# A change to a kernel

A Trainium2 kernel in Tile for eight cores. Each change is traced through the code before it is run; then its result is given, and at the end why.

## The kernel

This version passes the check below. Lines that stand in the diff are not repeated here, as marked.

~~~python
import math
import numpy as np
import concourse.bass as bass
import concourse.tile as tile
from concourse import mybir
from concourse.libnrt import (
    PhysicalAddress,
    get_dma_mask_from_physical,
    logical_to_physical_core_id,
)
_N_CORES = 8
BF = mybir.dt.bfloat16
F32 = mybir.dt.float32
ACT = mybir.ActivationFunctionType
ALU = mybir.AluOpType
# ... lines 16 to 22 stand in the diff
    a = np.abs(n)
    large = 8 + (a >= 12) * 1 + (a >= 16) * 1 + (a >= 23) * 1
    return ret + np.where(a < 8, a, large)
def _consts():
    import ml_dtypes
    eye = np.eye(128)
    cen = np.eye(128) - 1.0 / 128
    b = _buckets()
    R = np.zeros((128, 8, 32))
    L = np.zeros((128, 8, 32))
    for m in range(8):
        for jj in range(4):
            j = 4 * m + jj
            for i in range(32):
                R[jj * 32 + b[i, j], m, i] = 1
            L[jj * 32 : (jj + 1) * 32, m, j] = 1
# ... lines 39 to 379 stand in the diff
            for arm in tc.SwitchCoreId([mybir.EngineType.Pool, mybir.EngineType.SP], n=256):
                rank = arm.logical % 8
                node = arm.node_id_4
                root = logical_to_physical_core_id(arm.logical - rank, node, trn_type="TRN2")
                me = arm.pa.phys
                if rank == 0:
# ... lines 386 to 403 stand in the diff
                        cc.remote_dma(
                            land[:, c, rank, :],
                            obs[c][:].rearrange("p t d -> p (t d)"),
                            remote_sem=cc.sems[c],
                            pid=pa.pnc,
                            routing_id=pa.rid,
                            dma_engine_mask=get_dma_mask_from_physical(me, root),
                        )
~~~

## The check

Each version is built for the chip and then run in the instruction-level simulator with its race detector on. The run must end, and the outputs must be finite and agree with the reference within bounds. A version can fail by a data race, a semaphore race, a deadlock, NaN or inf, wrong values, a read of memory that it has not written, or a refusal by the build. The simulator fills memory that was never written with NaN and refuses most reads of bytes that still belong to an earlier tile. Tile gives a tile its slot at its first write; tiles of one tag take their slots in the order in which the code first writes them, while other ready work may be reordered; a deadlock over slots is found when the kernel is built.

## Change 1, to the kernel above

~~~diff
--- before.py
+++ after.py
@@ -16,7 +16,12 @@
 EPS = 1e-5
 G = 32
 def input_shard_spec():
-    return {"L0_attn_x": (("core_a", "core_b", "hbm"), None, None)}
+    w = ("core_a", "core_b", "hbm")
+    spec = {"L0_attn_x": (w, None, None)}
+    for k in ("w1", "w2", "h1", "h2"):
+        spec["L0_ffn_%s_w" % k] = (w, None)
+        spec["L0_ffn_%s_s" % k] = (w,)
+    return spec
 def _buckets():
     n = -(np.arange(G)[None, :] - np.arange(G)[:, None])
     ret = (n < 0) * 16
@@ -39,341 +44,371 @@
     return np.concatenate(
         [eye, cen, R.reshape(128, 256), L.reshape(128, 256)], axis=1
     ).astype(ml_dtypes.bfloat16)
-ROWS = [
-    ("L0_attn_ln_g", 1),
-    ("L0_attn_ln_b", 1),
-    ("L0_attn_b_qk", 1),
-    ("L0_attn_os_gamma", 4),
-    ("L0_attn_os_beta", 4),
-    ("L0_attn_b_out", 1),
-    ("L0_ffn_w1_s", 4),
-    ("L0_ffn_w2_s", 4),
-    ("L0_ffn_h1_s", 4),
-    ("L0_ffn_h2_s", 4),
-    ("L0_ffn_w3_s", 1),
-]
+K1, C1 = 0.703952253, 2.38924456
+MAGIC = 0x5F1FFFF9
 def kernel(tc: tile.TileContext, ins: dict, outs: list) -> None:
     nc = tc.nc
     P = 128
     out = outs[0]
     cst = nc.inline_tensor(_consts(), name="cst")
+    V, S, T, GP = nc.vector, nc.scalar, nc.tensor, nc.gpsimd
     from contextlib import ExitStack
     with ExitStack() as es:
         cp = es.enter_context(tc.tile_pool(name="const", bufs=1))
         wk = es.enter_context(tc.tile_pool(name="work", bufs=2))
-        ps_w = es.enter_context(tc.psum_pool(name="psw", bufs=1))
-        ps_m = es.enter_context(tc.psum_pool(name="psm", bufs=3))
-        ps_l = es.enter_context(tc.psum_pool(name="psl", bufs=2))
-        x = cp.tile([P, 4, P], BF, name="x")
-        nc.sync.dma_start(
-            out=x[:], in_=ins["L0_attn_x"][:, :, :].flatten_outer_dims().rearrange("(t p) d -> p t d", p=P)
-        )
+        ps = es.enter_context(tc.psum_pool(name="ps", bufs=4))
+        pl = es.enter_context(tc.psum_pool(name="pl", bufs=2))
+        def bank(dt=F32, name="b"):
+            return ps.tile([P, 512 if dt == F32 else 1024], dt, name=name, tag="m")
+        x = cp.tile([P, 2, 2, P], BF, name="x")
+        xsrc = ins["L0_attn_x"][:, :, :].rearrange("c (p t) d -> c p t d", t=2)
+        rows = cp.tile([16, P], BF, name="rows")
+        rows2 = cp.tile([5, P], BF, name="rows2")
         cs = cp.tile([P, 768], BF, name="cs")
+        eye, cen = cs[:, 0:128], cs[:, 128:256]
+        wqk = cp.tile([P, P], BF, name="wqk")
+        wh = cp.tile([P, 512], BF, name="wh")
+        bh = cp.tile([1, 512], BF, name="bh")
+        wo = cp.tile([P, 2, P], BF, name="wo")
+        w12 = cp.tile([P, P], BF, name="w12")
+        h12 = cp.tile([P, 512], BF, name="h12")
+        s12 = cp.tile([P, 2], BF, name="s12")
+        w3 = cp.tile([P, 512], BF, name="w3")
+        def vec(name):
+            a = ins[name]
+            return a[:, :] if len(a.shape) == 2 else a[:].rearrange("(k d) -> k d", d=P)
+        LNG, LNB, BQK, GA, BE = 0, 1, 2, 3, 7
+        BO, S3, EMB = 0, 1, 2
+        nc.sync.dma_start(out=x[:, 0], in_=xsrc[0])
+        nc.scalar.dma_start(out=rows[LNG : LNG + 1, :], in_=vec("L0_attn_ln_g"))
+        nc.sync.dma_start(out=rows[LNB : LNB + 1, :], in_=vec("L0_attn_ln_b"))
         nc.scalar.dma_start(out=cs[:], in_=cst[:, :])
-        eye, cen = cs[:, 0:128], cs[:, 128:256]
-        nrow = sum(k for _, k in ROWS) + 1
-        rows = cp.tile([nrow, P], BF, name="rows")
-        at = {}
-        o = 0
-        for name, k in ROWS:
-            src = ins[name]
-            src = src[:, :] if len(src.shape) == 2 else src[:].rearrange("(k d) -> k d", d=P)
-            nc.gpsimd.dma_start(out=rows[o : o + k, :], in_=src)
-            at[name] = o
-            o += k
+        nc.sync.dma_start(out=x[:, 1], in_=xsrc[1])
+        nc.sync.dma_start(out=wqk[:], in_=ins["L0_attn_W_qk"][:, :])
+        nc.sync.dma_start(out=wh[:], in_=ins["L0_attn_W_h"][:, :])
+        for q, k in ((0, "w1"), (1, "w2")):
+            nc.sync.dma_start(out=w12[64 * q : 64 * q + 64, :], in_=ins["L0_ffn_%s_w" % k][:, :])
+        for q, k in ((0, "h1"), (1, "h2")):
+            nc.sync.dma_start(out=h12[64 * q : 64 * q + 64, :], in_=ins["L0_ffn_%s_w" % k][:, :])
+        nc.sync.dma_start(out=wo[:], in_=ins["L0_attn_W_out"][:, :].rearrange("(k p) d -> p k d", p=P))
+        nc.sync.dma_start(out=w3[:], in_=ins["L0_ffn_w3_w"][:, :])
+        GP.dma_start(out=rows[BQK : BQK + 1, :], in_=vec("L0_attn_b_qk"))
+        GP.dma_start(out=rows[GA : GA + 4, :], in_=vec("L0_attn_os_gamma"))
+        GP.dma_start(out=rows[BE : BE + 4, :], in_=vec("L0_attn_os_beta"))
+        nc.scalar.dma_start(out=bh[:], in_=ins["L0_attn_b_h"][:].rearrange("(o d) -> o d", o=1))
+        for c, (a, b) in enumerate((("w1", "w2"), ("h1", "h2"))):
+            for q, k in ((0, a), (1, b)):
+                (GP if c else nc.scalar).dma_start(
+                    out=s12[64 * q : 64 * q + 64, c : c + 1],
+                    in_=ins["L0_ffn_%s_s" % k][:].rearrange("(d o) -> d o", o=1),
+                )
+        GP.dma_start(out=rows2[BO : BO + 1, :], in_=vec("L0_attn_b_out"))
+        GP.dma_start(out=rows2[S3 : S3 + 1, :], in_=vec("L0_ffn_w3_s"))
+        emb = ins["L0_attn_rel_emb"][:, :].rearrange("b o -> o b")
         for q in range(4):
-            nc.gpsimd.dma_start(
-                out=rows[o : o + 1, 32 * q : 32 * q + 32],
-                in_=ins["L0_attn_rel_emb"][:, :].rearrange("b o -> o b"),
+            nc.sync.dma_start(out=rows2[EMB : EMB + 1, 32 * q : 32 * q + 32], in_=emb)
+        ones = cp.tile([1, 256], BF, name="ones")
+        V.memset(ones[:], 1.0)
+        biasT = cp.tile([P, P], BF, name="biasT")
+        V.memset(biasT[:], -1e30)
+        warm = cp.tile([1, 1], BF, name="warm")
+        S.activation(warm[:], ones[:, 0:1], ACT.Silu)
+        def rsqrt(v, tag):
+            shp = list(v.shape)
+            y0 = wk.tile(shp, F32, name="y0" + tag)
+            t = wk.tile(shp, F32, name="t" + tag)
+            w = wk.tile(shp, F32, name="w" + tag)
+            r = wk.tile(shp, F32, name="r" + tag)
+            V.tensor_scalar(
+                y0[:].bitcast(mybir.dt.int32), v[:].bitcast(mybir.dt.int32), -0.5, float(MAGIC), ALU.mult, ALU.add
             )
-        at["emb"] = o
-        wh = cp.tile([P, 512], BF, name="wh")
-        nc.sync.dma_start(out=wh[:], in_=ins["L0_attn_W_h"][:, :])
-        wqk = cp.tile([P, P], BF, name="wqk")
-        nc.sync.dma_start(out=wqk[:], in_=ins["L0_attn_W_qk"][:, :])
-        bh = cp.tile([1, 512], BF, name="bh")
-        nc.scalar.dma_start(out=bh[:], in_=ins["L0_attn_b_h"][:].rearrange("(o d) -> o d", o=1))
-        wo = cp.tile([P, 2, P], BF, name="wo")
-        nc.scalar.dma_start(out=wo[:], in_=ins["L0_attn_W_out"][:, :].rearrange("(k p) d -> p k d", p=P))
-        w1 = cp.tile([P, 4, P], BF, name="w1")
-        nc.sync.dma_start(out=w1[:], in_=ins["L0_ffn_w1_w"][:, :].rearrange("(k p) d -> p k d", p=P))
-        w2 = cp.tile([P, 4, P], BF, name="w2")
-        nc.scalar.dma_start(out=w2[:], in_=ins["L0_ffn_w2_w"][:, :].rearrange("(k p) d -> p k d", p=P))
-        h1 = cp.tile([P, 4, 512], BF, name="h1")
-        nc.sync.dma_start(out=h1[:], in_=ins["L0_ffn_h1_w"][:, :].rearrange("(k p) d -> p k d", p=P))
-        h2 = cp.tile([P, 4, 512], BF, name="h2")
-        nc.sync.dma_start(out=h2[:], in_=ins["L0_ffn_h2_w"][:, :].rearrange("(k p) d -> p k d", p=P))
-        w3 = cp.tile([P, 512], BF, name="w3")
-        nc.scalar.dma_start(out=w3[:], in_=ins["L0_ffn_w3_w"][:, :])
-        ones = cp.tile([1, 256], BF, name="ones")
-        nc.vector.memset(ones[:], 1.0)
-        mhalf = cp.tile([P, 4], F32, name="mhalf")
-        nc.vector.memset(mhalf[:], -0.5)
-        biasT = cp.tile([P, P], BF, name="biasT")
-        nc.gpsimd.memset(biasT[:], -1e30)
-        rp = ps_w.tile([P, 64], BF, name="rp", tag="w")
-        nc.tensor.transpose(rp[:, :nrow], rows[:, :], cs[:nrow, :nrow])
-        cols = cp.tile([P, nrow], F32, name="cols")
-        nc.vector.tensor_copy(cols[:], rp[:, :nrow])
-        def col(name, k=0):
-            return cols[:, at[name] + k : at[name] + k + 1]
-        ga, be = at["L0_attn_os_gamma"], at["L0_attn_os_beta"]
-        hc = cp.tile([P, 2, 4], F32, name="hc")
-        for h, sc in ((0, 1.0 / G), (1, 1.0 / 256)):
-            for w, base in ((0, ga), (1, be)):
-                nc.gpsimd.tensor_scalar(
-                    hc[:, w, h : h + 1], cols[:, base + h : base + h + 1], sc, None, ALU.mult
-                )
-        for w, base in ((0, ga), (1, be)):
-            nc.gpsimd.tensor_copy(hc[:, w, 2:4], cols[:, base + 2 : base + 4])
-        re = cp.tile([P, 8, 32], BF, name="re")
-        nc.gpsimd.tensor_scalar(
-            re[:], cs[:, 256:512].rearrange("p (m i) -> p m i", m=8), col("emb"), None, ALU.mult
-        )
-        bp = ps_w.tile([P, 32], F32, name="bp", tag="w")
-        for m in range(8):
-            nc.tensor.matmul(
-                bp[:32, :],
-                lhsT=cs[:, 512 + 32 * m : 544 + 32 * m],
-                rhs=re[:, m, :],
-                start=(m == 0),
-                stop=(m == 7),
-            )
-        for q in range(4):
-            nc.vector.tensor_scalar(
-                biasT[32 * q : 32 * q + 32, 32 * q : 32 * q + 32],
-                bp[:32, :],
-                math.sqrt(128.0),
-                None,
-                ALU.mult,
-            )
-        wos = cp.tile([P, 2], F32, name="wos")
-        nc.vector.tensor_reduce(wos[:], wo[:], mybir.AxisListType.X, ALU.add)
-        nc.vector.tensor_scalar(wos[:], wos[:], 1.0 / P, None, ALU.mult)
-        woc = cp.tile([P, 2, P], BF, name="woc")
-        for k in range(2):
-            nc.vector.tensor_scalar(woc[:, k, :], wo[:, k, :], wos[:, k : k + 1], None, ALU.subtract)
-        bob = cp.tile([P, 1], BF, name="bob")
-        nc.vector.tensor_copy(bob[:], col("L0_attn_b_out"))
-        bop = ps_w.tile([P, P], F32, name="bop", tag="w")
-        nc.tensor.matmul(bop[:1, :], lhsT=bob[:], rhs=cen, start=True, stop=True)
-        bor = cp.tile([1, 2, P], BF, name="bor")
-        for k in range(2):
-            nc.vector.tensor_copy(bor[:, k, :], bop[:1, :])
-        w1T = cp.tile([P, 4, P], BF, name="w1T")
-        w2T = cp.tile([P, 4, P], BF, name="w2T")
-        h1T = cp.tile([P, 4, 512], BF, name="h1T")
-        h2T = cp.tile([P, 4, 512], BF, name="h2T")
-        w3T = cp.tile([P, 4, P], BF, name="w3T")
-        w1c = cp.tile([P, 4, P], BF, name="w1c")
-        w2c = cp.tile([P, 4, P], BF, name="w2c")
-        h1c = cp.tile([P, 4, 512], BF, name="h1c")
-        h2c = cp.tile([P, 4, 512], BF, name="h2c")
-        for dst, src, nm in ((w1c, w1, "w1"), (w2c, w2, "w2"), (h1c, h1, "h1"), (h2c, h2, "h2")):
-            for k in range(4):
-                nc.gpsimd.tensor_scalar(
-                    dst[:, k, :], src[:, k, :], col("L0_ffn_%s_s" % nm, k), None, ALU.mult
-                )
-        tog = [0]
-        def evac(dst, src):
-            tog[0] ^= 1
-            if tog[0]:
-                nc.vector.tensor_copy(dst, src)
-            else:
-                nc.scalar.activation(dst, src, ACT.Copy)
-        tp = ps_w.tile([P, 2, 4, P], BF, name="tp", tag="w")
-        for w, src in ((0, w1c), (1, w2c)):
-            for k in range(4):
-                nc.tensor.transpose(tp[:, w, k, :], src[:, k, :], eye)
-        nc.vector.tensor_copy(w1T[:], tp[:, 0])
-        nc.vector.tensor_copy(w2T[:], tp[:, 1])
-        for dst, src in ((h1T, h1c), (h2T, h2c)):
-            for i2 in range(2):
-                tp = ps_w.tile([P, 2, 4, P], BF, name="tp", tag="w")
-                for ii in range(2):
-                    for k in range(4):
-                        i = 2 * i2 + ii
-                        nc.tensor.transpose(
-                            tp[:, ii, k, :], src[:, k, 128 * i : 128 * i + 128], eye
-                        )
-                evac(dst[:, 2 * i2 : 2 * i2 + 2, :], tp[:].rearrange("p a k o -> p a (k o)"))
-        c3 = cp.tile([P, P], BF, name="c3")
-        nc.vector.tensor_scalar(c3[:], cen, col("L0_ffn_w3_s"), None, ALU.mult)
-        wp = ps_w.tile([P, 4, P], F32, name="wp", tag="w")
-        for k in range(4):
-            nc.tensor.matmul(
-                wp[:, k, :], lhsT=w3[:, 128 * k : 128 * k + 128], rhs=c3[:], start=True, stop=True
-            )
-        evac(w3T[:], wp[:])
-        obs = []
-        for c in range(2):
-            xt = x[:, 2 * c : 2 * c + 2, :]
+            V.tensor_tensor(t[:], v[:], y0[:], ALU.mult)
+            V.tensor_tensor(t[:], t[:], y0[:], ALU.mult)
+            V.scalar_tensor_tensor(w[:], t[:], -C1, y0[:], ALU.add, ALU.mult)
+            V.tensor_tensor(t[:], v[:], w[:], ALU.mult)
+            V.scalar_tensor_tensor(t[:], t[:], 0.5 * K1 ** 3, w[:], ALU.mult, ALU.mult)
+            V.scalar_tensor_tensor(r[:], t[:], -1.5 * K1, w[:], ALU.add, ALU.mult)
+            return r
+        st_ = {}
+        def ln0(c):
+            d = st_[c] = {}
+            xt = x[:, c]
             st = wk.tile([P, 2, 6], F32, name="st")
             mv = wk.tile([P, 2, 2], F32, name="mv")
             for t in range(2):
-                nc.vector.bn_stats(st[:, t, :], xt[:, t, :])
-                nc.vector.bn_aggr(mv[:, t, :], st[:, t, :])
+                V.bn_stats(st[:, t, :], xt[:, t, :])
+                V.bn_aggr(mv[:, t, :], st[:, t, :])
             va = wk.tile([P, 4], F32, name="va")
-            nc.vector.tensor_scalar(va[:, 0:2], mv[:, :, 1], EPS, None, ALU.add)
-            nc.vector.tensor_scalar(va[:, 2:4], mv[:, :, 1], 1.0 + EPS, EPS * EPS, ALU.mult, ALU.add)
-            rr = wk.tile([P, 4], F32, name="rr")
-            nc.gpsimd.tensor_tensor(rr[:], va[:], mhalf[:], ALU.pow)
+            V.tensor_scalar(va[:, 2:4], mv[:, :, 1], 1.0 + EPS, EPS * EPS, ALU.mult, ALU.add)
+            V.tensor_scalar(va[:, 0:2], mv[:, :, 1], EPS, None, ALU.add)
+            rr = rsqrt(va, "0")
             n = wk.tile([P, 2, P], BF, name="n")
             xp = wk.tile([P, 2, P], BF, name="xp")
-            xc = wk.tile([P, 2, P], F32, name="xc")
-            for t in range(2):
-                nc.vector.tensor_scalar(
+            np_ = bank(BF, "np_")[:, 0:256].rearrange("p (t q) -> p t q", t=2)
+            for t in range(2):
+                V.tensor_scalar(
                     n[:, t, :], xt[:, t, :], mv[:, t, 0:1], rr[:, 2 + t : 3 + t], ALU.subtract, ALU.mult
                 )
-            for t in range(2):
-                nc.vector.tensor_scalar(
+                T.transpose(np_[:, t, :], n[:, t, :], eye)
+            for t in range(2):
+                GP.tensor_scalar(
                     xp[:, t, :], xt[:, t, :], mv[:, t, 0:1], rr[:, t : t + 1], ALU.subtract, ALU.mult
                 )
-                nc.gpsimd.tensor_scalar(xc[:, t, :], xt[:, t, :], mv[:, t, 0:1], None, ALU.subtract)
-            np_ = ps_m.tile([P, 2, P], BF, name="np_", tag="m")
-            for t in range(2):
-                nc.tensor.transpose(np_[:, t, :], n[:, t, :], eye)
+            d.update(mv=mv, xp=xp, np_=np_)
+        def nt(c):
+            d = st_[c]
             nT = wk.tile([P, 256], BF, name="nT")
-            nc.vector.tensor_scalar(
-                nT[:], np_[:].rearrange("p t q -> p (t q)"), col("L0_attn_ln_g"), col("L0_attn_ln_b"),
+            V.tensor_scalar(
+                nT[:].rearrange("p (q t) -> p t q", t=2), d["np_"], cols[:, LNG : LNG + 1], cols[:, LNB : LNB + 1],
                 ALU.mult, ALU.add,
             )
-            qp = ps_m.tile([P, 256], F32, name="qp", tag="m")
-            nc.tensor.matmul(qp[:], lhsT=wqk[:], rhs=nT[:], start=True, stop=True)
+            d["nT"] = nT
+        def proj(c):
+            d = st_[c]
+            nT = d["nT"]
+            qp = bank(F32, "qp")[:, 0:256]
+            T.matmul(qp, lhsT=wqk[:], rhs=nT[:], start=True, stop=True)
             qk = wk.tile([P, 256], BF, name="qk")
-            nc.scalar.activation(qk[:], qp[:], ACT.Silu, bias=col("L0_attn_b_qk"))
-            hd = wk.tile([P, 4, 256], BF, name="hd")
-            for h in (0, 2, 1, 3):
-                nc.vector.tensor_scalar(
-                    hd[:, h, :], qk[:], hc[:, 0, h : h + 1], hc[:, 1, h : h + 1], ALU.mult, ALU.add
-                )
-            vp = ps_m.tile([P, 2, 256], F32, name="vp", tag="m")
-            for t in range(2):
-                nc.tensor.matmul(vp[:, t, :], lhsT=ones[:, :128], rhs=bh[:, 0:256], start=True, stop=False)
-                nc.tensor.matmul(
-                    vp[:, t, :], lhsT=nT[:, 128 * t : 128 * t + 128], rhs=wh[:, 0:256], start=False, stop=True
-                )
+            S.activation(qk[:], qp, ACT.Silu, bias=cols[:, BQK : BQK + 1])
+            vp = bank(F32, "vp")[:].rearrange("p (t e) -> p t e", t=2)
+            for t in range(2):
+                T.matmul(vp[:, t, :], lhsT=ones[:, :128], rhs=bh[:, 0:256], start=True, stop=False)
+                T.matmul(vp[:, t, :], lhsT=nT[:, 128 * t : 128 * t + 128], rhs=wh[:, 0:256], start=False, stop=True)
             v = wk.tile([P, 2, 256], BF, name="v")
-            nc.scalar.activation(v[:], vp[:], ACT.Silu)
-            gp = ps_m.tile([P, 2, 256], F32, name="gp", tag="m")
+            S.activation(v[:], vp, ACT.Silu)
+            gp = bank(F32, "gp")[:].rearrange("p (t e) -> p t e", t=2)
             for e in range(2):
                 es_ = slice(256 + 128 * e, 384 + 128 * e)
-                nc.tensor.matmul(gp[:, e, :], lhsT=bh[:, es_], rhs=ones[:], start=True, stop=False)
-                nc.tensor.matmul(gp[:, e, :], lhsT=wh[:, es_], rhs=nT[:], start=False, stop=True)
+                T.matmul(gp[:, e, :], lhsT=bh[:, es_], rhs=ones[:], start=True, stop=False)
+                T.matmul(gp[:, e, :], lhsT=wh[:, es_], rhs=nT[:], start=False, stop=True)
             gate = wk.tile([P, 2, 256], BF, name="gate")
-            nc.scalar.activation(gate[:], gp[:], ACT.Silu)
-            sp = ps_m.tile([P, 2, P], F32, name="sp", tag="m")
+            S.activation(gate[:], gp, ACT.Silu)
+            hd = wk.tile([P, 4, 256], BF, name="hd")
+            for h in (3, 1, 2, 0):
+                V.tensor_scalar(
+                    hd[:, h, :], qk[:], hc[:, 0, h : h + 1], hc[:, 1, h : h + 1], ALU.mult, ALU.add
+                )
+            d.update(v=v, gate=gate, hd=hd)
+        def scores(c):
+            d = st_[c]
+            hd = d["hd"]
+            lp = bank(F32, "lp")[:].rearrange("p (t e) -> p t e", t=2)
+            for t in range(2):
+                T.matmul(lp[:, t, :], lhsT=hd[:, 3, 128 * t : 128 * t + 128], rhs=hd[:, 1, :], start=True, stop=True)
+            sl = wk.tile([P, 2, 256], BF, name="sl")
+            S.activation(sl[:], lp, ACT.Copy)
+            sp = bank(F32, "sp")[:, 0:256].rearrange("p (t e) -> p t e", t=2)
             for t in range(2):
                 ts_ = slice(128 * t, 128 * t + 128)
-                nc.tensor.matmul(sp[:, t, :], lhsT=eye, rhs=biasT[:], start=True, stop=False)
-                nc.tensor.matmul(sp[:, t, :], lhsT=hd[:, 2, ts_], rhs=hd[:, 0, ts_], start=False, stop=True)
+                T.matmul(sp[:, t, :], lhsT=eye, rhs=biasT[:], start=True, stop=False)
+                T.matmul(sp[:, t, :], lhsT=hd[:, 2, ts_], rhs=hd[:, 0, ts_], start=False, stop=True)
             rl = wk.tile([P, 2, P], BF, name="rl")
-            nc.scalar.activation(rl[:], sp[:], ACT.Relu)
+            S.activation(rl[:], sp, ACT.Relu)
             at_ = wk.tile([P, 2, P], BF, name="at_")
-            nc.vector.tensor_tensor(at_[:], rl[:], rl[:], ALU.mult)
-            lp = ps_m.tile([P, 2, 256], F32, name="lp", tag="m")
-            for t in range(2):
-                nc.tensor.matmul(
-                    lp[:, t, :], lhsT=hd[:, 3, 128 * t : 128 * t + 128], rhs=hd[:, 1, :], start=True, stop=True
-                )
-            sl = wk.tile([P, 2, 256], BF, name="sl")
-            nc.vector.tensor_copy(sl[:], lp[:])
-            op = ps_m.tile([P, 2, 256], F32, name="op", tag="m")
+            V.tensor_tensor(at_[:], rl[:], rl[:], ALU.mult)
+            d.update(sl=sl, at=at_)
+        def attn(c):
+            d = st_[c]
+            v, sl, at_ = d["v"], d["sl"], d["at"]
+            op = bank(F32, "op")[:].rearrange("p (t e) -> p t e", t=2)
             for e in range(2):
                 es_ = slice(128 * e, 128 * e + 128)
                 for t in range(2):
-                    nc.tensor.matmul(
-                        op[:, e, :], lhsT=v[:, t, es_], rhs=sl[:, t, :], start=(t == 0), stop=False
-                    )
+                    T.matmul(op[:, e, :], lhsT=v[:, t, es_], rhs=sl[:, t, :], start=(t == 0), stop=False)
                 for t in range(2):
                     ts_ = slice(128 * t, 128 * t + 128)
-                    nc.tensor.matmul(
-                        op[:, e, ts_], lhsT=v[:, t, es_], rhs=at_[:, t, :], start=False, stop=(t == 1)
+                    T.matmul(op[:, e, ts_], lhsT=v[:, t, es_], rhs=at_[:, t, :], start=False, stop=(t == 1))
+            gT = wk.tile([P, 2, 256], BF, name="gT")
+            V.tensor_tensor(gT[:], op, d["gate"][:], ALU.mult)
+            yp = bank(F32, "yp")[:, 0:256]
+            T.matmul(yp, lhsT=eye, rhs=d["xp"][:].rearrange("p t d -> p (t d)"), start=True, stop=False)
+            T.matmul(yp, lhsT=ones[:, :128], rhs=bor[:].rearrange("p t d -> p (t d)"), start=False, stop=False)
+            yp = yp.rearrange("p (t d) -> p t d", t=2)
+            gv = gT[:].rearrange("p e (q t) -> p e t q", t=2)
+            for t in range(2):
+                for e in range(2):
+                    T.matmul(
+                        yp[:, t, :], lhsT=gv[:, e, t, :], rhs=woc[:, e, :], start=False, stop=(t == 1 and e == 1)
                     )
-            gT = wk.tile([P, 2, 256], BF, name="gT")
-            nc.vector.tensor_tensor(gT[:], op[:], gate[:], ALU.mult)
-            yp = ps_m.tile([P, 2, P], F32, name="yp", tag="m")
-            nc.tensor.matmul(
-                yp[:].rearrange("p t d -> p (t d)"), lhsT=eye, rhs=xp[:].rearrange("p t d -> p (t d)"),
-                start=True, stop=False,
-            )
-            nc.tensor.matmul(
-                yp[:].rearrange("p t d -> p (t d)"), lhsT=ones[:, :128], rhs=bor[:].rearrange("p t d -> p (t d)"),
-                start=False, stop=False,
-            )
-            for t in range(2):
-                for e in range(2):
-                    nc.tensor.matmul(
-                        yp[:, t, :], lhsT=gT[:, e, 128 * t : 128 * t + 128], rhs=woc[:, e, :],
-                        start=False, stop=(t == 1 and e == 1),
-                    )
-            def rms(src, tag):
-                sq = wk.tile([P, 2, P], BF, name="sq" + tag)
-                ss = wk.tile([P, 2], F32, name="ss" + tag)
-                for t in range(2):
-                    nc.scalar.activation(sq[:, t, :], src[:, t, :], ACT.Square, accum_out=ss[:, t : t + 1])
-                vv = wk.tile([P, 2], F32, name="vv" + tag)
-                nc.gpsimd.tensor_scalar(vv[:], ss[:], 1.0 / P, EPS, ALU.mult, ALU.add)
-                r = wk.tile([P, 2], F32, name="r" + tag)
-                nc.gpsimd.tensor_tensor(r[:], vv[:], mhalf[:, 0:2], ALU.pow)
-                return r
+            d["yp"] = yp
+        RS = 1.0 / math.sqrt(P)
+        def rms(src, tag, bias=None):
+            sq = wk.tile([P, 2, P], BF, name="sq" + tag)
+            ss = wk.tile([P, 2], F32, name="ss" + tag)
+            for t in range(2):
+                kw = {"bias": bias[:, t : t + 1]} if bias is not None else {}
+                S.activation(sq[:, t, :], src[:, t, :], ACT.Square, scale=RS, accum_out=ss[:, t : t + 1], **kw)
+            vv = wk.tile([P, 2], F32, name="vv" + tag)
+            V.tensor_scalar(vv[:], ss[:], EPS, None, ALU.add)
+            return rsqrt(vv, tag)
+        def mid(c):
+            d = st_[c]
+            yp, mv = d["yp"], d["mv"]
+            nm = wk.tile([P, 2], F32, name="nm")
+            V.tensor_scalar(nm[:], mv[:, :, 0], -RS, None, ALU.mult)
             r1 = rms(yp, "1")
             x1 = wk.tile([P, 2, P], F32, name="x1")
             for t in range(2):
-                nc.vector.scalar_tensor_tensor(
-                    x1[:, t, :], yp[:, t, :], r1[:, t : t + 1], xc[:, t, :], ALU.mult, ALU.add
-                )
-            r2 = rms(x1, "2")
+                V.scalar_tensor_tensor(x1[:, t, :], yp[:, t, :], r1[:, t : t + 1], x[:, c, t, :], ALU.mult, ALU.add)
+            r2 = rms(x1, "2", nm)
             z = wk.tile([P, 2, P], BF, name="z")
-            x1m = wk.tile([P, 2, P], F32, name="x1m")
-            for t in range(2):
-                nc.vector.tensor_scalar(z[:, t, :], x1[:, t, :], r2[:, t : t + 1], None, ALU.mult)
-                nc.gpsimd.tensor_scalar(x1m[:, t, :], x1[:, t, :], mv[:, t, 0:1], None, ALU.add)
-            zp = ps_m.tile([P, 2, P], BF, name="zp", tag="m")
-            for t in range(2):
-                nc.tensor.transpose(zp[:, t, :], z[:, t, :], eye)
+            zp = bank(BF, "zp")[:, 0:256]
+            for t in range(2):
+                V.tensor_scalar(
+                    z[:, t, :], x1[:, t, :], mv[:, t, 0:1], r2[:, t : t + 1], ALU.subtract, ALU.mult
+                )
+                T.transpose(zp[:, 128 * t : 128 * t + 128], z[:, t, :], eye)
             zT = wk.tile([P, 256], BF, name="zT")
-            nc.vector.tensor_copy(zT[:], zp[:].rearrange("p t q -> p (t q)"))
-            ap_ = ps_l.tile([P, 4, 256], F32, name="ap_", tag="l")
-            bp_ = ps_l.tile([P, 4, 256], F32, name="bp_", tag="l")
-            for k in range(4):
-                nc.tensor.matmul(ap_[:, k, :], lhsT=w1T[:, k, :], rhs=zT[:], start=True, stop=True)
-            for k in range(4):
-                nc.tensor.matmul(bp_[:, k, :], lhsT=w2T[:, k, :], rhs=zT[:], start=True, stop=True)
+            V.tensor_copy(zT[:], zp)
+            d.update(x1=x1, zT=zT)
+        def wslice(off, k):
+            return every[:, 2 * k : 2 * k + 2, off : off + 64]
+        def glu(c):
+            d = st_[c]
+            zT = d["zT"]
             sa = wk.tile([P, 4, 256], BF, name="sa")
             u0 = wk.tile([P, 4, 256], BF, name="u0")
+            ap_ = pl.tile([P, 4, 256], F32, name="ap_", tag="l")
+            bp_ = pl.tile([P, 4, 256], F32, name="bp_", tag="l")
+            for k2 in range(0, 4, 2):
+                for k in (k2, k2 + 1):
+                    T.matmul(ap_[:, k, :], lhsT=wslice(0, k), rhs=zT[:], start=True, stop=True)
+                for k in (k2, k2 + 1):
+                    T.matmul(bp_[:, k, :], lhsT=wslice(64, k), rhs=zT[:], start=True, stop=True)
             for k in range(0, 4, 2):
-                nc.scalar.activation(sa[:, k : k + 2, :], ap_[:, k : k + 2, :], ACT.Silu)
-                nc.vector.tensor_tensor(u0[:, k : k + 2, :], bp_[:, k : k + 2, :], sa[:, k : k + 2, :], ALU.mult)
-            prev = u0
-            for li, wT in enumerate((h1T, h2T)):
-                hp = ps_l.tile([P, 4, 256], F32, name="hp", tag="l")
-                u = wk.tile([P, 4, 256], BF, name="u%d" % (li + 1))
-                for k in range(4):
+                S.activation(sa[:, k : k + 2, :], ap_[:, k : k + 2, :], ACT.Silu)
+                V.tensor_tensor(u0[:, k : k + 2, :], bp_[:, k : k + 2, :], sa[:, k : k + 2, :], ALU.mult)
+            d["u"] = u0
+        def hid(c, li):
+            d = st_[c]
+            prev = d["u"]
+            hp = pl.tile([P, 4, 256], F32, name="hp", tag="l")
+            u = wk.tile([P, 4, 256], BF, name="u%d" % (li + 1))
+            for k2 in range(0, 4, 2):
+                for k in (k2, k2 + 1):
                     for i in range(4):
-                        nc.tensor.matmul(
-                            hp[:, k, :], lhsT=wT[:, i, 128 * k : 128 * k + 128], rhs=prev[:, i, :],
+                        T.matmul(
+                            hp[:, k, :], lhsT=wslice(128 + 256 * li + 64 * i, k), rhs=prev[:, i, :],
                             start=(i == 0), stop=(i == 3),
                         )
-                for k in range(0, 4, 2):
-                    nc.scalar.activation(u[:, k : k + 2, :], hp[:, k : k + 2, :], ACT.Gelu)
-                prev = u
-            fp = ps_m.tile([P, 2, P], F32, name="fp", tag="m")
+                S.activation(u[:, k2 : k2 + 2, :], hp[:, k2 : k2 + 2, :], ACT.Gelu)
+            d["u"] = u
+        def last(c):
+            d = st_[c]
+            prev = d["u"]
+            fp = bank(F32, "fp")[:, 0:256].rearrange("p (t d) -> p t d", t=2)
             for t in range(2):
                 for i in range(4):
-                    nc.tensor.matmul(
+                    T.matmul(
                         fp[:, t, :], lhsT=prev[:, i, 128 * t : 128 * t + 128], rhs=w3T[:, i, :],
                         start=(i == 0), stop=(i == 3),
                     )
             r3 = rms(fp, "3")
             ob = cp.tile([P, 2, P], BF, name="ob%d" % c)
             for t in range(2):
-                nc.vector.scalar_tensor_tensor(
-                    ob[:, t, :], fp[:, t, :], r3[:, t : t + 1], x1m[:, t, :], ALU.mult, ALU.add
-                )
-            obs.append(ob)
+                V.scalar_tensor_tensor(
+                    ob[:, t, :], fp[:, t, :], r3[:, t : t + 1], d["x1"][:, t, :], ALU.mult, ALU.add
+                )
+            d["ob"] = ob
+        ln0(0)
+        rp = bank(BF, "rp")[:, 0:16]
+        T.transpose(rp[:, :11], rows[:11, :], cs[:11, :11])
+        cols = cp.tile([P, 16], F32, name="cols")
+        V.tensor_copy(cols[:, :11], rp[:, :11])
+        hc = cp.tile([P, 2, 4], F32, name="hc")
+        for w, base in ((0, GA), (1, BE)):
+            V.tensor_scalar(hc[:, w, 0:1], cols[:, base : base + 1], 1.0 / G, None, ALU.mult)
+            V.tensor_scalar(hc[:, w, 1:2], cols[:, base + 1 : base + 2], 1.0 / 256, None, ALU.mult)
+            V.tensor_copy(hc[:, w, 2:4], cols[:, base + 2 : base + 4])
+        nt(0)
+        proj(0)
+        ln0(1)
+        rp2 = bank(BF, "rp2")[:, 0:16]
+        T.transpose(rp2[:, :3], rows2[:3, :], cs[:3, :3])
+        cols2 = cp.tile([P, 4], F32, name="cols2")
+        V.tensor_copy(cols2[:, :3], rp2[:, :3])
+        re = cp.tile([P, 8, 32], BF, name="re")
+        V.tensor_scalar(
+            re[:], cs[:, 256:512].rearrange("p (m i) -> p m i", m=8), cols2[:, EMB : EMB + 1], None, ALU.mult
+        )
+        bp = bank(F32, "bp")[:, 0:32]
+        for m in range(8):
+            T.matmul(
+                bp[:32, :], lhsT=cs[:, 512 + 32 * m : 544 + 32 * m], rhs=re[:, m, :], start=(m == 0), stop=(m == 7)
+            )
+        for q in range(4):
+            V.tensor_scalar(
+                biasT[32 * q : 32 * q + 32, 32 * q : 32 * q + 32], bp[:32, :], math.sqrt(128.0), None, ALU.mult
+            )
+        sf = cp.tile([P, 2], F32, name="sf")
+        V.tensor_copy(sf[:], s12[:])
+        w12s = cp.tile([P, P], BF, name="w12s")
+        V.tensor_scalar(w12s[:], w12[:], sf[:, 0:1], None, ALU.mult)
+        h12s = cp.tile([P, 512], BF, name="h12s")
+        V.tensor_scalar(h12s[:], h12[:], sf[:, 1:2], None, ALU.mult)
+        wt = bank(BF, "wt")[:, 0:640]
+        T.transpose(wt[:, 0:128], w12s[:], eye)
+        for i in range(4):
+            T.transpose(wt[:, 128 + 128 * i : 256 + 128 * i], h12s[:, 128 * i : 128 * i + 128], eye)
+        mine = cp.tile([P, 640], BF, name="mine")
+        V.tensor_copy(mine[:, 0:128], wt[:, 0:128])
+        V.tensor_copy(
+            mine[:, 128:640].rearrange("p (h i o) -> p h i o", h=2, i=4),
+            wt[:, 128:640].rearrange("p (i h o) -> p h i o", h=2, i=4),
+        )
+        every = cp.tile([P, 8, 640], BF, name="every")
+        with tc.collective(replica_groups=[list(range(8))], shared_outs=[every[:]], sems=3) as cc:
+            cuts = ((0, 128), (128, 384), (384, 640))
+            incs = []
+            for i, (a, b) in enumerate(cuts):
+                incs.append(
+                    cc.remote_dma_broadcast_einops(
+                        every[:, :, a:b], mine[:, a:b], remote_sem=cc.sems[i], repeat="R p f -> S p R f"
+                    )
+                )
+            for i, (a, b) in enumerate(cuts):
+                cc.wait_inc(cc.sems[i], incs[i], acquire=[every[:, :, a:b]])
+        scores(0)
+        nt(1)
+        proj(1)
+        wos = cp.tile([P, 2], F32, name="wos")
+        V.tensor_reduce(wos[:], wo[:], mybir.AxisListType.X, ALU.add)
+        V.tensor_scalar(wos[:], wos[:], 1.0 / P, None, ALU.mult)
+        woc = cp.tile([P, 2, P], BF, name="woc")
+        for k in range(2):
+            V.tensor_scalar(woc[:, k, :], wo[:, k, :], wos[:, k : k + 1], None, ALU.subtract)
+        bob = cp.tile([P, 1], BF, name="bob")
+        V.tensor_copy(bob[:], cols2[:, BO : BO + 1])
+        bop = bank(F32, "bop")[:, 0:128]
+        T.matmul(bop[:1, :], lhsT=bob[:], rhs=cen, start=True, stop=True)
+        bor = cp.tile([1, 2, P], BF, name="bor")
+        for k in range(2):
+            V.tensor_copy(bor[:, k, :], bop[:1, :])
+        c3 = cp.tile([P, P], BF, name="c3")
+        w3T = cp.tile([P, 4, P], BF, name="w3T")
+        def w3prep():
+            V.tensor_scalar(c3[:], cen, cols2[:, S3 : S3 + 1], None, ALU.mult)
+            wp = bank(F32, "wp")[:].rearrange("p (k o) -> p k o", k=4)
+            for k in range(4):
+                T.matmul(wp[:, k, :], lhsT=w3[:, 128 * k : 128 * k + 128], rhs=c3[:], start=True, stop=True)
+            S.activation(w3T[:], wp, ACT.Copy)
+        attn(0)
+        mid(0)
+        scores(1)
+        glu(0)
+        attn(1)
+        w3prep()
+        mid(1)
+        glu(1)
+        hid(0, 0)
+        hid(1, 0)
+        hid(0, 1)
+        hid(1, 1)
+        last(0)
+        last(1)
+        obs = [st_[0]["ob"], st_[1]["ob"]]
         land = cp.tile([P, 2, 8, 256], BF, name="land")
-        orow = out[:, :, :].flatten_outer_dims().rearrange("(r c t p) d -> c p r t d", r=8, c=2, t=2)
+        orow = out[:, :, :].rearrange("(r c) (p t) d -> c p r (t d)", c=2, t=2)
         with tc.collective(
             replica_groups=[list(range(8))], shared_outs=[land[:]], sems=2
         ) as cc:
@@ -386,18 +421,14 @@
                     cc.wait_entry_barrier(synchronizes=[land[:]])
                     for c in range(2):
                         nc.sync.dma_start(
-                            out=orow[c][:, 0], in_=obs[c][:]
+                            out=orow[c][:, 0], in_=obs[c][:].rearrange("p t d -> p (t d)")
                         )
                         inc = 0
                         for r in range(1, 8):
                             ph = logical_to_physical_core_id(arm.logical + r, node, trn_type="TRN2")
                             inc += bin(get_dma_mask_from_physical(ph, root)).count("1")
                         cc.wait_inc(cc.sems[c], inc, acquire=[land[:, c]])
-                        for t in range(2):
-                            nc.sync.dma_start(
-                                out=orow[c][:, 1:8, t],
-                                in_=land[:, c, 1:8, 128 * t : 128 * t + 128],
-                            )
+                        nc.sync.dma_start(out=orow[c][:, 1:8], in_=land[:, c, 1:8, :])
                 else:
                     pa = PhysicalAddress.from_phys(root, node_id=node)
                     for c in range(2):
~~~

### Trace

1. Hunks in order.
   - `input_shard_spec`: shards w1, w2, h1, h2 weights and scales over the eight cores.
   - Setup: `ps` (tag "m", 4 bufs), `pl` (tag "l", 2 bufs); x as [P,2,2,P]; `rows`/`rows2`; shard tiles `w12`, `h12`, `s12`; loads spread over three queues.
   - `rsqrt` replaces Pool `pow`; the chunk body splits into stages `ln0` to `last`.
   - New collective with 3 semaphores gathers `mine` [P,640] into `every` [P,8,640].
   - Output: `orow` is re-paired as `(p t)`, with one store per chunk from `land`.

2. Shard shapes. The removed code read w1 as `(k p) d` with four k blocks, so 512 rows; an eighth is 64. `w12[64 * q : 64 * q + 64, :]` takes 64 x 128, `h12` takes 64 x 512, and `s12` takes 64 scales per half column. All 128 partitions of both `s12` columns are written before `V.tensor_copy(sf[:], s12[:])`.

3. Row tiles. `rows` receives 0, 1, 2, 3..6 and 7..10; the transpose reads `rows[:11, :]`. `rows2` receives 0, 1, 2, the last in four pieces of 32, and three rows are read. Eleven and three are odd counts of 2-byte transpose outputs. Does that harm a neighbour? The Trainium skill's PSUM page says that an odd count zeroes the half-word after the last element. That is column 11 or 3 of a private bank, and the copies stop at `rp[:, :11]` and `rp2[:, :3]`. The highest later use is `base + 4` = 11, exclusive.

4. Queue change for the loads: sync and scalar now carry vectors that Pool carried, and the DMA page allows casts only from GpSimd. `b_h` and x were already loaded uncast by those queues into BF tiles, but the dtype of ln_g, ln_b, rel_emb and the scales is not printed. A differing dtype cannot be shown from the text; a small residue stays.

5. `rsqrt`. The seed is MAGIC - i/2 in fp32 arithmetic. The integer near 1.6e9 is rounded to a step of about 128, a relative error near 1e-5 in y0, which the refinement absorbs. Next w = (t - C1)·y0, so y1 = -K1·w. Then y2 = y1(1.5 - 0.5·v·y1²) = w(0.5·K1³·v·w² - 1.5·K1). The last three instructions compute exactly this, signs included. Inputs contain EPS or EPS², so they are positive. The int32 bitcasts are 4-byte SBUF operands on Vector.

6. Token order. `xsrc` puts token 2p+t at partition p, slot t. `np_[:, t, q]` therefore holds token 2q+t, and the `nT` write through `"p (q t) -> p t q"` restores sequence order. Groups of 32 in `biasT` and the 256-column matmuls then see consecutive tokens. On return, `gv = ... "p e (q t) -> p e t q"` picks tokens 2q+t for `yp[:, t, :]`, matching `xp` and `x[:, c, t, :]`. The output view `(p t)` with `(t d)` merged matches `obs[c]` and `land`: [128,7,256] against [128,7,256].

7. Residual algebra. Formerly x1 was centred and the mean was added back. Now x1 = yp·r1 + x. `rms(x1, "2", nm)` squares RS·x1 - RS·mean, z subtracts `mv[:, t, 0:1]`, and `ob` adds x1 itself. Equal. With scale RS the accumulator already holds the mean, so adding EPS alone is right.

8. Weight layout. `wt[:, 0:128]` is w1 rows (64), then w2 rows (64). `wslice(0, k)` takes ranks 2k and 2k+1, 64 columns each, giving output rows 128k..128k+127. For h, `wt` is (i, h, o) and `mine` is (h, i, o): offset 128 + 256·li + 64·i. The last is li=1, i=3: 576..639, inside 640. The scale is per output row, as before. Stationary operands [128,2,64] step in free dimensions only.

9. PSUM space. Each "m" bank is 2048 B: 4 banks. Each "l" tile is 4096 B: 2 x 2 = 4 banks. Total 8 of 8. `wt` uses 1280 B.

10. Can tag "m" deadlock? First writes run: np_(0), rp, qp, vp, gp, np_(1), rp2, bp, wt, lp, sp, then qp(1). np_(0) is freed by `nt(0)` before gp needs its slot. np_(1) stays until `nt(1)`, which the code puts after `scores(0)`. If lp needs that very slot, `nt(1)` depends only on np_(1) and `cols`, both ready, and needs no PSUM slot, so other ready work may run it. Later yp(0) is held while zp(0) opens, and yp(1) while wp and zp(1) open: at most three held. No cycle. Tag "l": ap_ and bp_ are freed by the Silu and multiply before glu(1), and each `hid` takes one. Closed.

11. Work slots. Each `wk` name is first written twice, once per chunk; `rsqrt` suffixes "0" to "3" keep its names apart. With bufs=2 no reuse happens at all.

12. Accumulation. In `yp` one start covers all 256 columns, then only accumulating writes follow. In `op`, e=1's start clears bits after e=0 has ended. `ap_`, `bp_` and `hp` finish each k before the next k starts in the same bank. Reads of `ap_[:, k : k + 2, :]` cover exactly one bank.

13. First collective. `mine` is fully written by two copies (128 + 512 columns) before the broadcasts. Cut i uses `cc.sems[i]` and waits `incs[i]`, returned by the same call, so no two cuts share a semaphore. The acquires cover 0:128, 128:384, 384:640: exactly the glu, li=0 and li=1 slices. Could a peer write before a core is ready, as no `wait_entry_barrier` is printed here? In the second collective the sending arm goes from `for c in range(2):` to `cc.remote_dma` with none either, while the root, which sends nothing, calls it explicitly. That suggests the send call carries the handshake, but the helper's internals are not printed. `every` is written by no local compute or load and is not reused, so early arrivals have no data of this kernel to overwrite, though that alone does not show that a core is ready.

14. Hang over the gather: each core's `mine` depends only on its own loads and transposes, never on `every`, so no circular wait between cores exists. No DMA transposes are in flight beside the remote writes.

15. Operands. Vector instructions with PSUM take one PSUM tensor each; Pool's remaining `xp` work is SBUF only. The 32-column `biasT` writes come from `bp[:32, :]` as before. The final wait count loop is untouched, and one store after `cc.wait_inc(cc.sems[c], inc, acquire=[land[:, c]])` replaces two.

16. Weighing: no fault is established. The riskiest new access is Tensor's read of `every` through `wslice`, closed by `cc.wait_inc(cc.sems[i], incs[i], acquire=[every[:, :, a:b]])`. Remaining doubt lies in unseen input dtypes and the broadcast helper. A pass is forecast.

Verdict before the run: it passes the check (chance of passing: 80 in 100).

### Result

The version was refused by the build.

~~~text
AssertionError: matmul: the stationary operand (lhsT) lowers to [[5120, 128], [640, 2], [1, 64]], which must be a [K, M] pattern with exactly one free dimension (got 3 dims including the partition dim); slice or rearrange lhsT so its free dims merge (the compiler back end: "RHS AP can only have one free dimension")
~~~

## Trying a fix

The build refuses a stationary operand with two free dims. In the message, 5120 is 8 * 640, the row of `every`; `[640, 2]` steps from rank 2k to 2k+1, and `[1, 64]` is that rank's 64 columns. `wslice` returns this view, `every[:, 2 * k : 2 * k + 2, off : off + 64]`. The two pieces lie 640 elements apart, so they cannot merge. Step 8 checked only that the steps were in free dimensions. The change set this off by gathering rank-major and passing the view as `lhsT` in `glu` and in `hid`. A repair can place the two ranks' 64 columns side by side. Copying each arrived cut into a block-major tile does this for all three uses and leaves the gather, its semaphores and its counts as they are. Changing the broadcast's pattern would depend on helper code that is not printed. The strided `gv[:, e, t, :]` has one free dim and needs no repair.

~~~diff
--- before.py
+++ after.py
@@ -263,5 +263,11 @@
             d.update(x1=x1, zT=zT)
         def wslice(off, k):
-            return every[:, 2 * k : 2 * k + 2, off : off + 64]
+            return wall[:, off // 64, 128 * k : 128 * k + 128]
+        def regroup(i):
+            a, b = cuts[i]
+            V.tensor_copy(
+                wall[:, a // 64 : b // 64, :].rearrange("p j (r o) -> p j r o", o=64),
+                every[:, :, a:b].rearrange("p r (j o) -> p j r o", o=64),
+            )
         def glu(c):
             d = st_[c]
@@ -358,4 +364,5 @@
         )
         every = cp.tile([P, 8, 640], BF, name="every")
+        wall = cp.tile([P, 10, 512], BF, name="wall")
         with tc.collective(replica_groups=[list(range(8))], shared_outs=[every[:]], sems=3) as cc:
             cuts = ((0, 128), (128, 384), (384, 640))
@@ -396,4 +403,5 @@
         mid(0)
         scores(1)
+        regroup(0)
         glu(0)
         attn(1)
@@ -401,6 +409,8 @@
         mid(1)
         glu(1)
+        regroup(1)
         hid(0, 0)
         hid(1, 0)
+        regroup(2)
         hid(0, 1)
         hid(1, 1)
~~~

Each stationary slice is now 128 adjacent elements of one block of `wall`. Offsets 0, 64 and 128 + 256·li + 64·i give blocks 0 to 9, and column 64·r + o is rank r's row, so the product is unchanged. The copies read only acquired cuts and use three free dims, as the copy into `mine` does. `wall` adds 10,240 bytes per partition and no PSUM. Later refusals and the unseen broadcast helper remain the main risks. Chance of passing: 77 in 100.

The patched version passed the check.

The run confirms that copying each cut into `wall` before its matmuls gives stationary slices that the build accepts and outputs within bounds; the patched version was not run on a chip. The patch cures the fault and keeps the sharding and the gather. It gives up `lhsT` straight from `every`: three Vector copies now stand between the arrivals and the matmuls that read them, and `wall` takes 10,240 bytes per partition. The printed code shows no other operand to mend.

## Why change 1 failed

The deciding rule comes from the build's message: a stationary operand is a `[K, M]` pattern with exactly one free dimension. Being inside the tile, and stepping in free dimensions alone, is not enough. Before the change the weights were transposed locally into block-major tiles, and each use took contiguous columns of one block, as in `wT[:, i, 128 * k : 128 * k + 128]`, so its pattern already had a single free dimension.

On a chip. The build refuses this version, so no program exists and nothing reaches a chip.

The trace in hindsight. Step 8 went wrong at "Stationary operands [128,2,64] step in free dimensions only." It wrote down the refused shape, tested that the partition came from dim 0, and assumed that a stationary operand may carry two free dimensions like other operands. The tile shape and the slice show that the dims stay apart; that a stationary operand needs them as one is a rule of the build, which the message states. The removed code gave only a hint, through its contiguous columns.

Step 15, the operand check, covered Vector and Pool and left out Tensor. Step 16 named the read of `every` through `wslice` as riskiest, but weighed only its arrival.

Step 10 has a harmless slip: `yp` is not held while the same chunk's `zp` opens. The first transpose into `zp` needs `z`, which needs `r2` and so both halves of `x1`, the last readers of `yp`. The slip only overcounts the slots in use.

Step 6's `gv[:, e, t, :]` is also a stationary operand, with one free dim of step 2; the patched version keeps it and passes.

To carry over. When a change feeds a new view of a tile to matmul as `lhsT`, write out the view's [step, count] pairs and check that its free dims merge into one: two free dims with counts above 1 merge only if the outer step equals the inner count times the inner step.
